# A change to a kernel

A Trainium2 kernel in raw Bass. Each change is traced through the code before it is run; then its result is given, and at the end why.

## The inputs

From the reference program:

~~~python
kernel_name = 'mk_macaron_d2_jaxref_r4_c2dba2'
~~~

The reference program's inputs, by name, type and shape:

~~~text
L0_attn_x: float32 [2, 2048, 256]
L0_attn_Wq: float32 [256, 256]
L0_attn_Wk: float32 [256, 256]
L0_attn_Wv: float32 [256, 256]
L0_attn_Wo: float32 [256, 256]
L0_attn_Wa: float32 [256, 16]
L0_attn_ba: float32 [16]
L0_attn_Wb: float32 [256, 16]
L0_attn_bb: float32 [16]
L0_attn_Wgd: float32 [256, 128]
L0_attn_Wgu: float32 [128, 256]
L0_attn_rms_w: float32 [16, 16]
L0_attn_qcw: float32 [256, 4]
L0_attn_qcb: float32 [256]
L0_attn_kcw: float32 [256, 4]
L0_attn_kcb: float32 [256]
L0_attn_vcw: float32 [256, 4]
L0_attn_vcb: float32 [256]
L0_ffn_gate_w: float32 [8, 256]
L0_ffn_gate_b: float32 [8]
L0_ffn_expert_w: float32 [8, 256, 256]
L0_ffn_expert_b: float32 [8, 256]
L1_attn_Wq: float32 [256, 256]
L1_attn_bq: float32 [256]
L1_attn_Wk: float32 [256, 256]
L1_attn_bk: float32 [256]
L1_attn_Wv: float32 [256, 256]
L1_attn_bv: float32 [256]
L1_attn_Wo: float32 [256, 256]
L1_attn_bo: float32 [256]
L1_attn_Whel: float32 [16, 64, 16]
L1_attn_bhel: float32 [16, 64]
L1_ffn_prototypes: float32 [32, 256]
L1_ffn_B: float32 [32, 16, 256]
L1_ffn_A: float32 [32, 256, 16]
L1_ffn_bias: float32 [32, 256]
L1_ffn_temp: float32 []
~~~

## The kernel

This version passes the check below. Parts that the changes do not touch are left out, as marked.

~~~python
import math
from contextlib import ExitStack
import concourse.bass as bass
# ... lines 4 to 9 stand in the diff
AX = mybir.AxisListType
P = 128
B = 2
T = 2048
N = B * T
D = 256
CT = D // P
BLK = 512
NBLK = N // BLK
X_PIECES = 4
LN_EPS = 1e-5
PRODUCTS = ((0, 0), (0, 1), (1, 0))
LOG_EXP_SET = "natural_log_exp_and_others"
class Scope:
    def __init__(self, nc, stage):
        self.nc, self.stage, self.stack, self.semaphores = nc, stage, ExitStack(), []
    def __enter__(self):
        return self
    def __exit__(self, *error):
        if self.semaphores:
# ... lines 30 to 32 left out
    def sb(self, name, shape, dtype=F32):
        return self.stack.enter_context(self.nc.sbuf_tensor(f"{self.stage}_{name}", shape, dtype))
    def ps(self, name, shape, dtype=F32):
        return self.stack.enter_context(self.nc.psum_tensor(f"{self.stage}_{name}", shape, dtype))
    def sem(self, name):
        self.semaphores.append(self.nc.alloc_semaphore(f"{self.stage}_{name}"))
        return self.semaphores[-1]
def tokens(i, size=BLK):
    return bass.ds(i * size, size)
def over_tiles(ap, tiles):
    return ap.unsqueeze(1).broadcast_to([ap.shape[0], tiles, ap.shape[1]])
def load_constants(nc, c, dram):
    loaded = nc.alloc_semaphore("constants_loaded")
    c["x_loaded"] = [nc.alloc_semaphore(f"x_loaded{piece}") for piece in range(X_PIECES)]
    with nc.Block() as block:
        @block.sync
        def _(sp):
            for name in ("mean_matrix", "identity", "head_sum"):
                sp.dma_start(c[name][:], dram[name]).then_inc(loaded, 16)
            for piece in range(X_PIECES):
                at = tokens(piece, N // X_PIECES)
# ... lines 54 to 58 left out
def layer_norm(nc, c, stage, xn, sums, parts=None, x_loaded=None):
    x, mean_matrix = c["x"], c["mean_matrix"]
    SLOTS = 4
    with Scope(nc, stage) as s:
        mean = s.ps("mean", [P, 2, BLK])
        var = s.ps("var", [P, 2, BLK])
        centred = s.sb("centred", [P, SLOTS, CT, BLK])
        squares = s.sb("squares", [P, SLOTS, CT, BLK])
        log_var = s.sb("log_var", [P, 2, BLK])
        rstd = s.sb("rstd", [P, 2, BLK])
        mean_ready, centred_ready, squares_ready = s.sem("mean_ready"), s.sem("centred_ready"), s.sem("squares_ready")
        var_ready, log_ready, rstd_ready, normed = s.sem("var_ready"), s.sem("log_ready"), s.sem("rstd_ready"), s.sem("normed")
        high_ready = s.sem("high_ready")
        with nc.Block() as block:
            @block.tensor
            def _(pe):
                for n in range(NBLK + 2):
# ... lines 76 to 83 left out
                    if n >= 2:
                        m = n - 2
                        pe.wait_ge(squares_ready, m + 1)
                        if m >= 2:
                            pe.wait_ge(log_ready, m - 1)
                        for tile in range(CT):
                            mm = nc.tensor.matmul(var[:, m % 2], mean_matrix[:], squares[:, m % SLOTS, tile], start=tile == 0, stop=tile == CT - 1)
                        mm.then_inc(var_ready, 1)
            @block.scalar
            def _(act):
                nc.scalar.preload_act_table_set(LOG_EXP_SET)
                for n in range(NBLK + 4):
                    if n < NBLK:
# ... lines 97 to 99 left out
                        nc.scalar.activation(squares[:, n % SLOTS], centred[:, n % SLOTS], ACT.Square).then_inc(squares_ready, 1)
                    if 2 <= n < NBLK + 2:
                        m = n - 2
                        act.wait_ge(var_ready, m + 1)
                        nc.scalar.activation(log_var[:, m % 2], var[:, m % 2], ACT.Ln, bias=c["ln_eps"][:, 0:1]).then_inc(log_ready, 1)
                        act.wait_ge(log_ready, m + 1)
                        if m >= 2:
                            act.wait_ge(normed, (m - 1) * CT)
                        nc.scalar.activation(rstd[:, m % 2], log_var[:, m % 2], ACT.Exp, scale=-0.5).then_inc(rstd_ready, 1)
                    if n >= 4 and parts is not None:
                        m = n - 4
                        act.wait_ge(normed, (m + 1) * CT)
                        nc.scalar.activation(parts[:, 0, :, tokens(m)], xn[:, :, tokens(m)], ACT.Copy).then_inc(high_ready, 1)
            @block.vector
            def _(dve):
                for n in range(NBLK + 5 if parts is not None else NBLK + 3):
                    if n < NBLK:
# ... lines 117 to 119 left out
                        nc.vector.tensor_tensor(centred[:, n % SLOTS], x[:, :, tokens(n)], over_tiles(mean[:, n % 2], CT), ALU.subtract
# ... lines 121 to 141 left out
def gated_experts(nc, c, dram, stage, x_loaded=None):
    E = dram["gate_w"].shape[2]
    x = c["x"]
    with Scope(nc, stage) as s:
# ... lines 146 to 153 left out
        bias = expert[:, :, CT * D:]
# ... lines 155 to 160 left out
        chosen = s.sb("chosen", [P, B, E])
# ... lines 162 to 169 left out
        high_ready, rest_ready = s.sem("high_ready"), s.sem("rest_ready")
        pre_ready, hidden_ready, added = s.sem("pre_ready"), s.sem("hidden_ready"), s.sem("added")
        SLOTS = 4
        PER_EXPERT = NBLK * CT
        CREDIT = 2 * PER_EXPERT
        with nc.Block() as block:
# ... lines 176 to 207 left out
            def _(act):
                for b in range(B):
                    act.wait_ge(gate_step, 5)
                    nc.scalar.activation(powers[:, b], logits[:, b], ACT.Exp,
                                         bias=minus_max[:, b:b + 1]).then_inc(powers_ready, 1)
# ... lines 213 to 217 left out
                def gelus(pair, last):
                    for k in range(2 * PER_EXPERT):
# ... lines 220 to 223 left out
                        nc.scalar.activation(hidden[:, k % SLOTS], pre[:, k % SLOTS], ACT.Gelu,
                                             bias=bias[:, k // PER_EXPERT, k % CT:k % CT + 1]
# ... lines 226 to 279 left out
def prototype_mixture(nc, c, dram, stage, result=None):
    NP = dram["proto_rows"].shape[0]
    RANK = dram["proto_B"].shape[2] // NP
    RT = NP * RANK // P
    TILES = N // P
    PER_BLK = BLK // P
    x = c["x"]
    with Scope(nc, stage) as s:
# ... lines 288 to 299 left out
        bias = s.sb("bias", [NP, D])
        spread = s.sb("spread", [NP, NP * RANK])
        numbers = s.sb("numbers", [P, NP])
        squares = s.sb("squares", [P, 2, CT, BLK])
# ... lines 304 to 306 left out
        which = s.sb("which", [P, TILES, 8], U32)
# ... lines 308 to 321 left out
        turned = s.ps("turned", [P, 2, BLK])
# ... lines 323 to 325 left out
        loaded, table_step = s.sem("loaded"), s.sem("table_step")
        squares_ready, d2_ready, clamped_ready, dist_ready = s.sem("squares_ready"), s.sem("d2_ready"), s.sem("clamped_ready"), s.sem("dist_ready")
        turned_ready, route_step, ratio_ready, picked_ready = s.sem("turned_ready"), s.sem("route_step"), s.sem("ratio_ready"), s.sem("picked_ready")
        mix_turned_ready, mix_ready = s.sem("mix_turned_ready"), s.sem("mix_ready")
        stored = s.sem("stored")
# ... lines 331 to 335 left out
        CREDIT = 4
        with nc.Block() as block:
# ... lines 338 to 347 left out
            def turn_distances(pe, n):
                pe.wait_ge(dist_ready, n + 1)
                for k in range(PER_BLK):
                    tile = n * PER_BLK + k
                    half, at = divmod(tile * NP, BLK)
                    mm = nc.tensor.transpose(turned[:, half, at:at + NP], dist[:, tile * P:(tile + 1) * P], c["identity"][0:NP, 0:NP])
# ... lines 354 to 375 left out
                        mm = nc.tensor.transpose(mix_turned[0:NP, n % 2, k * P:(k + 1) * P], picked[:, 0, n * PER_BLK + k], c["identity"][:])
# ... lines 377 to 428 left out
            def _(act):
                for n in range(NBLK + 1):
                    if n < NBLK:
                        if n >= 2:
                            act.wait_ge(d2_ready, n - 1)
                        nc.scalar.activation(squares[:, n % 2], xn[:, :, tokens(n)], ACT.Square).then_inc(squares_ready, 1)
# ... lines 435 to 438 left out
                for table, parts in TABLES:
                    nc.scalar.activation(parts[:, 0], table[:], ACT.Copy).then_inc(tables_high, 1)
                nc.scalar.activation(spread_exact[:], spread[:], ACT.Copy).then_inc(tables_high, 1)
                act.wait_ge(route_step, 2 + 2 * TILES)
                nc.scalar.activation(ratio[:], gap[:], ACT.Exp).then_inc(ratio_ready, 1)
                for n in range(NBLK):
                    act.wait_ge(mix_turned_ready, n + 1)
                    nc.scalar.activation(mix_parts[:, 0, tokens(n)], mix_turned[0:NP, n % 2], ACT.Copy).then_inc(mix_high_ready, 1)
                act.sem_inc(wide_ready, AHEAD)
                with act.Fori(0, NBLK // 2) as pair:
                    for k in range(2 * RT):
# ... lines 450 to 452 left out
                        nc.scalar.activation(wide[:, k % 2], wide_sum[:, k % 2], ACT.Copy).then_inc(wide_ready, 1)
                        act.wait_ge(low_ready, count + 1 + AHEAD)
                        act.wait_ge(used, count + 1)
                        nc.scalar.activation(low_parts[:, 0, k % 4], low[:, k % 2], ACT.Copy).then_inc(low_high_ready, 1)
            @block.vector
            def _(dve):
# ... lines 459 to 470 left out
                for n in range(NBLK):
                    dve.wait_ge(d2_ready, n + 1)
                    nc.vector.tensor_scalar(dist[:, tokens(n)], d2[0:NP, n % 2], p2[:, 0:1], 0.0, ALU.add, ALU.max).then_inc(clamped_ready, 1)
                dve.wait_ge(turned_ready, NBLK)
                nc.vector.tensor_scalar(scores[:].rearrange("p t n -> p (t n)"), turned[:].rearrange("p a b -> p (a b)"),
# ... lines 476 to 482 left out
                nc.vector.tensor_tensor(gap[:], top[:, :, 1], top[:, :, 0], ALU.subtract).then_inc(route_step, 1)
                done = 2 + 2 * TILES
                dve.wait_ge(route_step, done)
                nc.vector.tensor_copy(whichf[:], which[:]).then_inc(route_step, 1)
                dve.wait_ge(ratio_ready, 1)
                nc.vector.tensor_scalar(share[:, 1], ratio[:], 1.0, None, ALU.add).then_inc(route_step, 1)
                dve.wait_ge(route_step, done + 2)
                nc.vector.reciprocal(share[:, 0], share[:, 1]).then_inc(route_step, 1)
                dve.wait_ge(route_step, done + 3)
                nc.vector.tensor_scalar(share[:, 0], share[:, 0], 0.5, None, ALU.mult).then_inc(route_step, 1)
                dve.wait_ge(route_step, done + 4)
                nc.vector.tensor_tensor(share[:, 1], share[:, 0], ratio[:], ALU.mult).then_inc(route_step, 1)
                for rank in range(2):
                    nc.vector.tensor_tensor(picked[:, rank], numbers[:].unsqueeze(1).broadcast_to([P, TILES, NP]),
                                            whichf[:, :, rank:rank + 1].broadcast_to([P, TILES, NP]), ALU.is_equal).then_inc(route_step, 1)
                dve.wait_ge(route_step, done + 7)
                for rank in range(2):
                    nc.vector.tensor_tensor(picked[:, rank], picked[:, rank],
                                            share[:, rank].unsqueeze(2).broadcast_to([P, TILES, NP]), ALU.mult).then_inc(route_step, 1)
                dve.wait_ge(route_step, done + 9)
                nc.vector.tensor_tensor(picked[:, 0], picked[:, 0], picked[:, 1], ALU.add).then_inc(picked_ready, 1)
                for n in range(NBLK):
                    dve.wait_ge(mix_high_ready, n + 1)
                    nc.vector.tensor_tensor(mix_parts[:, 1, tokens(n)], mix_turned[0:NP, n % 2], mix_parts[:, 0, tokens(n)], ALU.subtract
                                            ).then_inc(mix_ready, 1)
                dve.sem_inc(low_ready, AHEAD)
                dve.sem_inc(used, CREDIT)
                dve.sem_inc(added, CT)
                dve.sem_inc(low_rest_ready, AHEAD)
                with dve.Fori(0, NBLK // 2) as pair:
                    for k in range(2 * RT + 1):
# ... lines 514 to 518 left out
                        if k > 0 and k % RT == 0:
                            n = pair * 2 + k // RT - 1
                            dve.wait_ge(used, (n + 1) * RT + CREDIT)
                            for o in range(CT):
                                nc.vector.tensor_tensor(x[:, o, tokens(n)], x[:, o, tokens(n)], out[:, o], ALU.add).then_inc(added, 1)
HEADS = 16
HD = D // HEADS
HX = 64
PAIRS = HX // 2
BH = B * HEADS
QG = P // PAIRS
QT = T // P
LOGIT_SCALE = 1.0 / 64
DOT_SCALE = 8.0
MAX_ROW = HX + 3 * HD
V_SCALE = 16.0
PROB_SCALE = 256.0
ONES = 2 * HD
V_COLS = ONES + 1
def project_qkv(nc, c, dram, stage, xn, qk, v):
    with Scope(nc, stage) as s:
        w_qk = s.sb("w_qk", [P, 2, CT, D])
        w_v = s.sb("w_v", [P, CT, D])
        b_qk = s.sb("b_qk", [P, 2, CT])
        b_v = s.sb("b_v", [P, D])
        v_sum = s.sb("v_sum", [P, 2, D])
        high = s.sb("high", [P, 2, T], F16)
        rest = s.sb("rest", [P, 2, T], F16)
        acc = s.ps("acc", [P, 4, BLK])
        loaded, acc_ready, qk_ready, v_ready = s.sem("loaded"), s.sem("acc_ready"), s.sem("qk_ready"), s.sem("v_ready")
        high_ready, rest_ready, v_step = s.sem("high_ready"), s.sem("rest_ready"), s.sem("v_step")
# ... lines 550 to 555 stand in the diff
                for tile, table in ((w_qk, "att_w_qk"), (w_v, "att_w_v"), (b_qk, "att_b_qk"), (b_v, "att_b_v")):
                    sp.dma_start(tile[:], dram[table]).then_inc(loaded, 16)
                for r in range(len(steps) // HALF):
                    w, tile, n = steps[r * HALF]
                    rows = w * BH * HD + (n // HALF) * D + tile * P
                    sp.wait_ge(rest_ready, (r + 1) * HALF)
                    sp.dma_start(dram["att_dot"][0, rows:rows + P], high[:, r % 2]).then_inc(stored[r % 2], 16)
                    sp.dma_start(dram["att_dot"][1, rows:rows + P], rest[:, r % 2]).then_inc(stored[r % 2], 16)
                for slot in range(2):
                    sp.wait_ge(stored[slot], len(steps) // HALF * 16)
            @block.tensor
            def _(pe):
                pe.wait_ge(loaded, 64)
                for k, (w, tile, n) in enumerate(steps):
                    if k >= 4:
                        pe.wait_ge(qk_ready, k - 3)
                    for t in range(CT):
                        mm = nc.tensor.matmul(acc[:, k % 4], w_qk[:, w, t, tile * P:(tile + 1) * P], xn[:, t, tokens(n)],
                                              start=t == 0, stop=t == CT - 1)
                    mm.then_inc(acc_ready, 1)
                for i in range(N // P):
                    k = len(steps) + i
                    if i < 4:
                        pe.wait_ge(qk_ready, k - 3)
                    else:
                        pe.wait_ge(v_ready, i - 3)
                    for t in range(CT):
                        mm = nc.tensor.matmul(acc[:, k % 4, 0:D], xn[:, t, i * P:(i + 1) * P], w_v[:, t], start=t == 0, stop=t == CT - 1)
                    mm.then_inc(acc_ready, 1)
            @block.scalar
# ... lines 586 to 592 stand in the diff
                for k, (w, tile, n) in enumerate(steps):
                    r, at = divmod(k, HALF)
                    scale = 1.0 if w else DOT_SCALE
# ... lines 596 to 605 stand in the diff
                    nc.vector.tensor_tensor(v_sum[:, i % 2], acc[:, k % 4, 0:D], b_v[:], ALU.add).then_inc(v_ready, 1)
                    by_head = v_sum[:, i % 2].rearrange("p (h d) -> p h d", h=HEADS)
                    columns = v[:, i // QT * HEADS:(i // QT + 1) * HEADS, i % QT]
                    dve.wait_ge(v_ready, i + 1)
                    nc.vector.tensor_scalar(columns[:, :, 0:HD], by_head, V_SCALE, None, ALU.mult).then_inc(v_step, 1)
                    dve.wait_ge(v_step, 2 * i + 1)
                    nc.vector.scalar_tensor_tensor(columns[:, :, HD:ONES], by_head, V_SCALE, columns[:, :, 0:HD],
# ... lines 613 to 745 stand in the diff
        WIDE = 64
        q = s.sb("q", [P, SLOTS, 2, T], F16)
        k = s.sb("k", [P, SLOTS, 2, T], F16)
        probs = s.sb("probs", [P, 4, T // 2])
        high = s.sb("high", [P, 4, T // 2], F16)
        rest = s.sb("rest", [P, 4, T // 2], F16)
        v_head = s.sb("v_head", [P, SLOTS, QT, WIDE], F16)
        maxima = s.sb("maxima", [P, QT * 4])
        tile_max = s.sb("tile_max", [P, QT])
        shift_row = s.sb("shift_row", [QT, P], F16)
        out_copy = s.sb("out_copy", [P, 2, BLK])
        scores = s.ps("scores", [P, 2, T // 2])
        peek = s.ps("peek", [P, 2, BLK])
        out = s.ps("out", [P, 2, BLK])
        ones_ready = s.sem("ones_ready")
        loaded = [s.sem(f"loaded{slot}") for slot in range(SLOTS)]
        shift_stored = [s.sem(f"shift_stored{slot}") for slot in range(SLOTS)]
        out_stored = [s.sem(f"out_stored{half}") for half in range(2)]
        v_ready, peek_ready, peek_read = s.sem("v_ready"), s.sem("peek_ready"), s.sem("peek_read")
        max_step, shift_turned, shift_row_ready = s.sem("max_step"), s.sem("shift_turned"), s.sem("shift_row_ready")
        scores_ready, probs_ready, high_ready = s.sem("scores_ready"), s.sem("probs_ready"), s.sem("high_ready")
        rest_a_ready, rest_b_ready, weighed, out_copied = s.sem("rest_a_ready"), s.sem("rest_b_ready"), s.sem("weighed"), s.sem("out_copied")
        STEPS = 2 * QT
# ... lines 769 to 777 left out
        W_CREDIT, H_CREDIT, R_CREDIT, K_CREDIT, O_CREDIT = 2 * STEPS, 4, 4, 2, 2
# ... lines 779 to 786 left out
        with nc.Block() as block:
            @block.sync
            def _(sp):
                hel, dot = dram["att_hel"], dram["att_dot"]
                def load(quad, slot):
                    head = quad * SLOTS + slot
                    at_q, at_k = bass.ds(head * PAIRS, PAIRS), bass.ds(head * PAIRS + BH * PAIRS, PAIRS)
                    for parity in range(2):
                        rows = slice(parity * PAIRS, (parity + 1) * PAIRS)
                        more_rows = slice(HX + parity * PAIRS, HX + (parity + 1) * PAIRS)
                        for tile, rows_of, number, source in (
                                (q, rows, 0, hel[0, parity, at_q]), (k, rows, 0, hel[0, parity, at_k]),
                                (q, rows, 1, hel[0, parity, at_q]), (k, rows, 1, hel[1, parity, at_k]),
                                (q, more_rows, 1, hel[1, parity, at_q]), (k, more_rows, 1, hel[0, parity, at_k])):
                            sp.dma_start(tile[rows_of, slot, number], source).then_inc(loaded[slot], 16)
                    for part, (q_part, k_part) in enumerate(((0, 0), (0, 1), (1, 0))):
                        rows = slice(HX + part * HD, HX + (part + 1) * HD)
                        sp.dma_start(q[rows, slot, 0], dot[q_part, bass.ds(head * HD, HD)]).then_inc(loaded[slot], 16)
                        sp.dma_start(k[rows, slot, 0], dot[k_part, bass.ds(head * HD + BH * HD, HD)]).then_inc(loaded[slot], 16)
# ... lines 806 to 809 left out
                def store_out(quad, slot, half):
                    head = quad * SLOTS + slot
                    sp.wait_ge(out_copied, head * 2 + half + 1 + O_CREDIT)
                    for j in (1, 0):
                        queries = tokens(half * 2 + j)
                        for part in range(2):
                            sp.dma_start(dram["att_o"][part, bass.ds(head * HD, HD), queries], out_copy[j * WIDE + part * HD:j * WIDE + (part + 1) * HD, half]
                                         ).then_inc(out_stored[half], 16)
                        sp.dma_start(dram["att_sum"][bass.ds(head, 1), queries], out_copy[j * WIDE + ONES:j * WIDE + V_COLS, half]).then_inc(out_stored[half], 16)
                def follow(quad, slot, last):
                    if exists(last, slot, 3):
                        sp.wait_ge(scores_ready, (quad * SLOTS + slot) * STEPS + 1)
# ... lines 822 to 830 left out
                with sp.Fori(0, QUADS - 1) as quad:
# ... lines 832 to 835 left out
                for half in range(2):
                    sp.wait_ge(out_stored[half], BH * 96 + 1)
            @block.gpsimd
            def _(pool):
                for slot in range(SLOTS):
                    nc.gpsimd.memset(v_head[:, slot, :, V_COLS:], 0.0)
                pool.sem_inc(rest_b_ready, R_CREDIT)
                with pool.Fori(0, QUADS) as quad:
                    for slot in range(SLOTS):
                        head = quad * SLOTS + slot
                        pool.wait_ge(weighed, (head + 1) * STEPS)
                        nc.gpsimd.tensor_copy(v_head[:, slot, :, 0:V_COLS], v[:, bass.ds(head, 1)].squeeze(1)).then_inc(v_ready, 1)
                        for step in range(STEPS):
                            pool.wait_ge(high_ready, head * STEPS + step + 1 + H_CREDIT)
                            pool.wait_ge(rest_a_ready, head * STEPS + step + R_CREDIT)
                            nc.gpsimd.tensor_tensor(rest[:, step % 4, SPLIT:], probs[:, step % 4, SPLIT:], high[:, step % 4, SPLIT:],
                                                    ALU.subtract).then_inc(rest_b_ready, 1)
            @block.tensor
            def _(pe):
                def peek_scores(quad, slot, numbers):
                    head = quad * SLOTS + slot
                    for m in numbers:
                        tile, blk = divmod(m, 4)
# ... lines 859 to 866 left out
                    nc.tensor.transpose(out[0:QT, 0, 0:P], tile_max[:], c["identity"][:]).then_inc(shift_turned, 1)
                def score(quad, slot, step):
                    half, tile = divmod(step, QT)
# ... lines 870 to 878 left out
                def weigh(quad, slot, step):
                    half, tile = divmod(step, QT)
# ... lines 881 to 997 left out
def project_out(nc, c, dram, stage):
    x = c["x"]
    ROWS = P // BH
    with Scope(nc, stage) as s:
# ... lines 1002 to 1004 left out
        inv = s.sb("inv", [P, CT, N])
        parts = s.sb("parts", [P, 2, CT, N])
        acc = s.ps("acc", [P, 2, CT, BLK])
        sums_loaded, inverted, inv_stored, tables_loaded = s.sem("sums_loaded"), s.sem("inverted"), s.sem("inv_stored"), s.sem("tables_loaded")
        inv_loaded, loaded = ([s.sem(f"{name}{b}") for b in range(B)] for name in ("inv_loaded", "loaded"))
        whole, att_ready, acc_ready, added = s.sem("whole"), s.sem("att_ready"), s.sem("acc_ready"), s.sem("added")
        with nc.Block() as block:
# ... lines 1012 to 1044 left out
            def _(dve):
                def add(n):
# ... lines 1047 to 1065 left out
def helical_attention(nc, c, dram, stage):
    dram["att_dot"] = nc.dram_tensor("att_dot", (2, 2 * BH * HD, T), F16, kind="Internal").ap()
    dram["att_hel"] = nc.dram_tensor("att_hel", (2, 2, 2 * BH * PAIRS, T), F16, kind="Internal").ap()
# ... lines 1069 to 1071 left out
    with Scope(nc, stage) as s:
        v = s.sb("v", [P, BH, QT, V_COLS], F16)
        with Scope(nc, f"{stage}_prepare") as prepare:
            qk = prepare.sb("qk", [P, CT, 2, N])
# ... lines 1076 to 1087 left out
SPAN = 64
CHUNK = 8
CHUNKS = SPAN // CHUNK
# ... lines 1091 to 1094 left out
DECAY = Q_IN + CHUNK * HD
RECORD = DECAY + 1
def delta_gates(nc, c, dram, stage, xn):
    with Scope(nc, stage) as s:
# ... lines 1099 to 1105 left out
        acc = s.ps("acc", [P, 2, BLK])
        acc_down = s.ps("acc_down", [P, 2, BLK])
        acc_up = s.ps("acc_up", [P, 2, CT, BLK])
        loaded, ab_sum, ab_ready, ab_clipped = s.sem("loaded"), s.sem("ab_sum"), s.sem("ab_ready"), s.sem("ab_clipped")
        down_sum, down_ready, up_sum, gate_ready, stored = s.sem("down_sum"), s.sem("down_ready"), s.sem("up_sum"), s.sem("gate_ready"), s.sem("stored")
# ... lines 1111 to 1165 left out
def delta_projections(nc, c, dram, stage, xn, qkv):
    with Scope(nc, stage) as s:
# ... lines 1168 to 1170 left out
        acc = s.ps("acc", [P, 4, BLK])
        loaded, zeroed, acc_ready, pre_ready, first_tap_done, tap_done, silu_done = (
            s.sem("loaded"), s.sem("zeroed"), s.sem("acc_ready"), s.sem("pre_ready"), s.sem("first_tap_done"), s.sem("tap_done"), s.sem("silu_done"))
        rounds = [(w, tile) for w in range(3) for tile in range(CT)]
        PER_ROUND = (TAPS - 1) * B
        HALF = NBLK // B
        with nc.Block() as block:
# ... lines 1178 to 1194 left out
            def _(act):
                def silu(r):
                    w, tile = rounds[r]
                    for b in range(B):
                        act.wait_ge(tap_done, r * PER_ROUND + (TAPS - 2) * B + b + 1)
                        part = qkv[:, w, tile, b * T:(b + 1) * T]
                        nc.scalar.activation(part, part, ACT.Silu, bias=taps[:, w, tile, TAPS:TAPS + 1]).then_inc(silu_done, 1)
                act.wait_ge(zeroed, 1)
                for r in range(len(rounds)):
                    if r >= 2:
                        act.wait_ge(tap_done, (r - 1) * PER_ROUND)
                    for n in range(NBLK):
# ... lines 1207 to 1209 left out
                        if n % HALF == HALF - 1:
# ... lines 1211 to 1213 left out
                            nc.scalar.activation(qkv[:, w, tile, b * T:(b + 1) * T], pre[:, r % 2, b, 0:T], ACT.Copy,
                                                 scale=taps[:, w, tile, 0:1]).then_inc(first_tap_done, 1)
# ... lines 1216 to 1219 left out
            def _(dve):
                nc.vector.memset(pre[:, :, :, 0:TAPS - 1], 0.0).then_inc(zeroed, 1)
                for r, (w, tile) in enumerate(rounds):
                    for tap in range(1, TAPS):
                        for b in range(B):
                            part = qkv[:, w, tile, b * T:(b + 1) * T]
# ... lines 1226 to 1231 left out
def delta_normalise(nc, c, dram, stage, qkv):
    with Scope(nc, stage) as s:
        squares = s.sb("squares", [P, 2, BLK])
        log_sq = s.sb("log_sq", [P, 2, BLK])
        inv = s.sb("inv", [P, 2, BLK])
        sums = s.ps("sums", [P, 2, BLK])
        squares_ready, sums_ready, log_ready, inv_ready, unit_ready = (
            s.sem("squares_ready"), s.sem("sums_ready"), s.sem("log_ready"), s.sem("inv_ready"), s.sem("unit_ready"))
        negated, stored = s.sem("negated"), s.sem("stored")
        steps = [(w, tile, n) for w in range(2) for tile in range(CT) for n in range(NBLK)]
        with nc.Block() as block:
# ... lines 1243 to 1281 left out
            def _(dve):
                for tile in range(CT):
                    nc.vector.tensor_scalar(qkv[:, 2, tile], qkv[:, 2, tile], -1.0, None, ALU.mult).then_inc(negated, 1)
                for k, (w, tile, n) in enumerate(steps):
                    dve.wait_ge(inv_ready, k + 1)
                    part = qkv[:, w, tile, tokens(n)]
                    nc.vector.scalar_tensor_tensor(part, inv[:, k % 2], 1e6, part, ALU.min, ALU.mult).then_inc(unit_ready, 1)
def delta_chunks(nc, c, dram, stage, number):
    PARTS = P // BH
    RUNS = T // SPAN // PARTS // 2
    N_CHUNKS = RUNS * CHUNKS
    C = CHUNK
    with Scope(nc, stage) as s:
# ... lines 1295 to 1303 left out
        loaded, zeroed, terms_ready, terms_read, g_step = s.sem("loaded"), s.sem("zeroed"), s.sem("terms_ready"), s.sem("terms_read"), s.sem("g_step")
        own_ready, own_read = s.sem("own_ready"), s.sem("own_read")
        solve_step, copied, pool_done, dve_done = s.sem("solve_step"), s.sem("copied"), s.sem("pool_done"), s.sem("dve_done")
        stored = [s.sem(f"stored{slot}") for slot in range(2)]
        rows = [(run, w, t) for run in range(RUNS) for w in range(2) for t in range(C) if w == 1 or t >= 1]
# ... lines 1309 to 1313 left out
        SLOTS = 4
# ... lines 1315 to 1417 left out
def delta_recurrence(nc, c, dram, stage):
    C = CHUNK
    LANES = 2
    JL = JQ // LANES
    with Scope(nc, stage) as s:
# ... lines 1423 to 1435 left out
        loaded = [s.sem(f"loaded{slot}") for slot in range(2)]
        stored = [s.sem(f"stored{slot}") for slot in range(2)]
# ... lines 1438 to 1440 left out
        ROUNDS = T // SPAN
# ... lines 1442 to 1449 left out
        with nc.Block() as block:
            @block.sync
            def _(sp):
                def load(pair, slot):
                    for b in range(B):
                        half = slice(b * P // B, (b + 1) * P // B)
# ... lines 1456 to 1459 left out
                def store(pair, slot):
                    sp.wait_ge(o_ready, (pair * 2 + slot + 1) * CHUNKS + O_CREDIT)
                    for b in range(B):
                        half = slice(b * P // B, (b + 1) * P // B)
# ... lines 1464 to 1566 left out
        squares = s.sb("squares", [P, 2, CT, BLK])
        log_sq = s.sb("log_sq", [P, 2, CT, BLK])
        inv = s.sb("inv", [P, 2, CT, BLK])
        sums = s.ps("sums", [P, 2, CT, BLK])
        acc = s.ps("acc", [P, 2, CT, BLK])
        tables_loaded, loaded = s.sem("tables_loaded"), [s.sem(f"loaded{b}") for b in range(B)]
        eps_ready, squares_ready, sums_ready, log_ready, inv_ready, step_done, acc_ready, added = (
            s.sem("eps_ready"), s.sem("squares_ready"), s.sem("sums_ready"), s.sem("log_ready"), s.sem("inv_ready"),
            s.sem("step_done"), s.sem("acc_ready"), s.sem("added"))
# ... lines 1576 to 1645 left out
        dram[name] = nc.dram_tensor(name, (B, T // SPAN, D, SPAN), F32, kind="Internal").ap()
# ... lines 1647 to 1657 left out
    for part in range(2):
# ... lines 1659 to 1666 left out
            "identity": s.sb("identity", [P, P]),
# ... lines 1668 to 1731 left out
    arrays, dram = {}, {}
    for name, a in lay_out({k: np.asarray(v) for k, v in inputs.items()}).items():
        arrays[f"in_{name}"] = a
        dram[name] = nc.dram_tensor(f"in_{name}", a.shape, mybir.dt.from_np(a.dtype), kind="ExternalInput").ap()
# ... lines 1736 to 1739 left out
~~~

## The check

Each version is built for the chip and then run in the instruction-level simulator with its race detector on. The run must end, and the outputs must be finite and agree with the reference within bounds. A version can fail by a data race, a semaphore race, a deadlock, NaN or inf, wrong values, a read of memory that it has not written, or a refusal by the build. The simulator fills memory that was never written with NaN and refuses most reads of bytes that still belong to an earlier tile.

## Change 1, to the kernel above

~~~diff
--- before.py
+++ after.py
@@ -4,6 +4,7 @@
 from concourse import mybir
 F32 = mybir.dt.float32
 F16 = mybir.dt.float16
+BF16 = mybir.dt.bfloat16
 U32 = mybir.dt.uint32
 ALU = mybir.AluOpType
 ACT = mybir.ActivationFunctionType
@@ -550,6 +551,10 @@
         stored = [s.sem(f"stored{slot}") for slot in range(2)]
         steps = [(w, tile, n) for w in range(2) for tile in range(CT) for n in range(NBLK)]
         HALF = NBLK // B
+        def natural(ap):
+            return ap.rearrange("p (c u) -> p u c", c=2)
+        def split_tokens(ap):
+            return ap.rearrange("p (u c) -> p u c", c=2)
         with nc.Block() as block:
             @block.sync
             def _(sp):
@@ -586,7 +591,7 @@
             def _(act):
                 for k, (w, tile, n) in enumerate(steps):
                     act.wait_ge(acc_ready, k + 1)
-                    nc.scalar.activation(qk[:, tile, w, tokens(n)], acc[:, k % 4], ACT.Identity,
+                    nc.scalar.activation(natural(qk[:, tile, w, tokens(n)]), split_tokens(acc[:, k % 4]), ACT.Identity,
                                          bias=b_qk[:, w, tile:tile + 1]).then_inc(qk_ready, 1)
             @block.vector
             def _(dve):
@@ -596,10 +601,11 @@
                     dve.wait_ge(qk_ready, k + 1)
                     if r >= 2:
                         dve.wait_ge(stored[r % 2], r // 2 * 32)
-                    nc.vector.tensor_scalar(high[:, r % 2, tokens(at)], qk[:, tile, w, tokens(n)], scale, None, ALU.mult).then_inc(high_ready, 1)
+                    nc.vector.tensor_scalar(split_tokens(high[:, r % 2, tokens(at)]), natural(qk[:, tile, w, tokens(n)]), scale, None, ALU.mult
+                                            ).then_inc(high_ready, 1)
                     dve.wait_ge(high_ready, k + 1)
-                    nc.vector.scalar_tensor_tensor(rest[:, r % 2, tokens(at)], qk[:, tile, w, tokens(n)], scale,
-                                                   high[:, r % 2, tokens(at)], ALU.mult, ALU.subtract).then_inc(rest_ready, 1)
+                    nc.vector.scalar_tensor_tensor(split_tokens(rest[:, r % 2, tokens(at)]), natural(qk[:, tile, w, tokens(n)]), scale,
+                                                   split_tokens(high[:, r % 2, tokens(at)]), ALU.mult, ALU.subtract).then_inc(rest_ready, 1)
                 for i in range(N // P):
                     k = len(steps) + i
                     dve.wait_ge(acc_ready, k + 1)
@@ -613,133 +619,154 @@
                                                    ALU.mult, ALU.subtract).then_inc(v_step, 1)
                 nc.vector.memset(v[:, :, :, ONES], V_SCALE)
 def helical_features(nc, c, dram, stage, qk):
+    ACC = 3
+    COMBOS = CT * 2 * 2
+    PART_ROWS = (0, 32, 64)
+    K_ROWS = PART_ROWS[-1] + COMBOS
+    STEPS = T // BLK
+    ROUNDS = 2 * CT * 2
+    HALF = BLK // 2
+    blocks = [(group, w, b, n) for group in range(2 * CT) for w in range(2) for b in range(B) for n in range(STEPS)]
     with Scope(nc, stage) as s:
         w_hel = s.sb("w", [P, CT, 2, 2, P])
-        bias = s.sb("bias", [P, CT, 2, 2])
-        raw = s.sb("raw", [P, 2, 2, BLK])
-        squares = s.sb("squares", [P, 2, 2, BLK])
+        bias = s.sb("bias", [P, COMBOS])
+        bias_part = s.sb("bias_part", [K_ROWS, 2, P], BF16)
+        bias_left = s.sb("bias_left", [K_ROWS, 2, P])
+        bias_rows = s.sb("bias_rows", [K_ROWS, P], BF16)
+        chosen = s.sb("chosen", [K_ROWS, COMBOS, BLK], BF16)
+        squares = s.sb("squares", [P, 2, BLK])
         norm_sq = s.sb("norm_sq", [P, 2, BLK])
         log_sq = s.sb("log_sq", [P, 2, BLK])
         inv = s.sb("inv", [P, 2, BLK])
         unit = s.sb("unit", [P, 2, 2, BLK])
         high = s.sb("high", [P, B, 2, 2, T // 2], F16)
         rest = s.sb("rest", [P, B, 2, 2, T // 2], F16)
-        acc = s.ps("acc", [P, 2, 2, BLK])
-        loaded, acc_ready, raw_ready, squares_ready = s.sem("loaded"), s.sem("acc_ready"), s.sem("raw_ready"), s.sem("squares_ready")
-        norm_ready, log_ready, inv_ready, unit_ready = s.sem("norm_ready"), s.sem("log_ready"), s.sem("inv_ready"), s.sem("unit_ready")
-        high_ready, rest_ready = s.sem("high_ready"), s.sem("rest_ready")
+        acc = s.ps("acc", [P, ACC, 2, BLK])
+        more_squares = s.ps("more_squares", [P, 2, BLK])
+        loaded, bias_loaded, bias_turned, bias_step, cleared, chosen_ready = (
+            s.sem("loaded"), s.sem("bias_loaded"), s.sem("bias_turned"), s.sem("bias_step"), s.sem("cleared"), s.sem("chosen_ready"))
+        acc_ready, squares_ready, norm_ready, log_ready = s.sem("acc_ready"), s.sem("squares_ready"), s.sem("norm_ready"), s.sem("log_ready")
+        inv_ready, unit_ready, high_ready, rest_ready = s.sem("inv_ready"), s.sem("unit_ready"), s.sem("high_ready"), s.sem("rest_ready")
         stored = [s.sem(f"stored{b}") for b in range(B)]
-        CREDIT = 2
-        STEPS = T // BLK
-        ROUNDS = 2 * CT * 2
-        def number(group, w, b, n):
-            return ((w + group * 2) * B + b) * STEPS + n
+        turned = more_squares[0:K_ROWS, 0, 0:P]
+        BIAS_STEPS = 10
+        def by_parity(ap):
+            return ap.rearrange("p i (c u) -> p i c u", c=2)
+        def choose(row):
+            at = slice(row, row + COMBOS)
+            return chosen[at], c["identity"][at, at].unsqueeze(2).broadcast_to([COMBOS, COMBOS, BLK])
         with nc.Block() as block:
             @block.sync
             def _(sp):
+                sp.dma_start(bias[:], dram["att_hel_b"].rearrange("p t h c -> p (t h c)")).then_inc(bias_loaded, 16)
                 sp.dma_start(w_hel[:], dram["att_hel_w"]).then_inc(loaded, 16)
-                sp.dma_start(bias[:], dram["att_hel_b"]).then_inc(loaded, 16)
-                for group in range(2 * CT):
-                    with sp.Fori(0, 2) as w:
-                        for b in range(B):
-                            sp.wait_ge(rest_ready, number(group, w, b, STEPS) + CREDIT)
-                            rows = bass.ds((w * B + b) * (HEADS * PAIRS) + group * P, P)
-                            for parity in range(2):
-                                for part, tile in ((0, high), (1, rest)):
-                                    sp.dma_start(dram["att_hel"][part, parity, rows].rearrange("r (i u) -> r i u", i=2),
-                                                 tile[:, b, :, parity]).then_inc(stored[b], 16)
+                for k, (group, w, b, n) in enumerate(blocks):
+                    if n == STEPS - 1:
+                        sp.wait_ge(rest_ready, k + 1)
+                        rows = slice((w * B + b) * (HEADS * PAIRS) + group * P, (w * B + b) * (HEADS * PAIRS) + (group + 1) * P)
+                        for parity in range(2):
+                            for part, tile in ((0, high), (1, rest)):
+                                sp.dma_start(dram["att_hel"][part, parity, rows].rearrange("r (i u) -> r i u", i=2),
+                                             tile[:, b, :, parity]).then_inc(stored[b], 16)
                 for b in range(B):
-                    sp.wait_ge(stored[b], ROUNDS * 64 + 1)
+                    sp.wait_ge(stored[b], ROUNDS * 64)
             @block.tensor
             def _(pe):
-                pe.wait_ge(loaded, 32)
-                for group in range(2 * CT):
+                pe.wait_ge(bias_loaded, 16)
+                for row in PART_ROWS:
+                    nc.tensor.matmul(turned[row:row + COMBOS], bias[:], c["identity"][:], start=True, stop=True).then_inc(bias_turned, 1)
+                pe.wait_ge(loaded, 16)
+                pe.wait_ge(bias_step, BIAS_STEPS)
+                pe.wait_ge(chosen_ready, 3)
+                for k, (group, w, b, n) in enumerate(blocks):
                     tile, half = divmod(group, 2)
-                    with pe.Fori(0, 2) as w:
-                        for b in range(B):
-                            for n in range(STEPS):
-                                k = number(group, w, b, n)
-                                pe.wait_ge(raw_ready, k * 2 + 2)
-                                pe.wait_ge(squares_ready, k * 2 + 2)
-                                for comp in range(2):
-                                    mm = nc.tensor.matmul(acc[:, n % 2, comp], w_hel[:, tile, half, comp],
-                                                          qk[:, tile].rearrange("p w n -> p (w n)")[:, bass.ds(w * N + b * T + n * BLK, BLK)],
-                                                          start=True, stop=True)
-                                mm.then_inc(acc_ready, 1)
+                    if k >= ACC:
+                        pe.wait_ge(unit_ready, k - ACC + 1)
+                    for comp in range(2):
+                        nc.tensor.matmul(acc[:, k % ACC, comp], w_hel[:, tile, half, comp], qk[:, tile, w, tokens(b * STEPS + n)], start=True, stop=False)
+                        mm = nc.tensor.matmul(acc[:, k % ACC, comp], bias_rows[:], chosen[:, group * 2 + comp], start=False, stop=True)
+                    mm.then_inc(acc_ready, 1)
             @block.scalar
             def _(act):
+                def square(k):
+                    act.wait_ge(acc_ready, k + 1)
+                    if k >= 2:
+                        act.wait_ge(norm_ready, k - 1)
+                    else:
+                        act.wait_ge(bias_step, BIAS_STEPS)
+                    nc.scalar.activation(squares[:, k % 2], acc[:, k % ACC, 0], ACT.Square).then_inc(squares_ready, 1)
+                    nc.scalar.activation(more_squares[:, k % 2], acc[:, k % ACC, 1], ACT.Square).then_inc(squares_ready, 1)
+                def inverse_length(k):
+                    act.wait_ge(norm_ready, k + 1)
+                    nc.scalar.activation(log_sq[:, k % 2], norm_sq[:, k % 2], ACT.Ln).then_inc(log_ready, 1)
+                    act.wait_ge(log_ready, k + 1)
+                    if k >= 2:
+                        act.wait_ge(unit_ready, k - 1)
+                    nc.scalar.activation(inv[:, k % 2], log_sq[:, k % 2], ACT.Exp, scale=-0.5).then_inc(inv_ready, 1)
                 nc.scalar.preload_act_table_set(LOG_EXP_SET)
-                act.sem_inc(raw_ready, 2 * CREDIT)
-                act.sem_inc(squares_ready, 2 * CREDIT)
-                act.sem_inc(log_ready, CREDIT)
-                def squares_and_raw(group, w, b, n):
-                    tile, half = divmod(group, 2)
-                    k = number(group, w, b, n)
-                    act.wait_ge(acc_ready, k + 1)
-                    act.wait_ge(norm_ready, k + 1)
-                    for comp in range(2):
-                        nc.scalar.activation(squares[:, n % 2, comp], acc[:, n % 2, comp], ACT.Square,
-                                             bias=bias[:, tile, half, comp:comp + 1]).then_inc(squares_ready, 1)
-                    act.wait_ge(unit_ready, k + 1)
-                    for comp in range(2):
-                        nc.scalar.activation(raw[:, n % 2, comp], acc[:, n % 2, comp], ACT.Identity,
-                                             bias=bias[:, tile, half, comp:comp + 1]).then_inc(raw_ready, 1)
-                def inverse_length(group, w, b, n):
-                    k = number(group, w, b, n)
-                    act.wait_ge(norm_ready, k + 1 + CREDIT)
-                    nc.scalar.activation(log_sq[:, n % 2], norm_sq[:, n % 2], ACT.Ln).then_inc(log_ready, 1)
-                    act.wait_ge(log_ready, k + 1 + CREDIT)
-                    act.wait_ge(unit_ready, k + 1)
-                    nc.scalar.activation(inv[:, n % 2], log_sq[:, n % 2], ACT.Exp, scale=-0.5).then_inc(inv_ready, 1)
-                for group in range(2 * CT):
-                    with act.Fori(0, 2) as w:
-                        steps = [(b, n) for b in range(B) for n in range(STEPS)]
-                        for at in range(len(steps) + 1):
-                            if at < len(steps):
-                                squares_and_raw(group, w, *steps[at])
-                            if at >= 1:
-                                inverse_length(group, w, *steps[at - 1])
+                act.wait_ge(cleared, 1)
+                nc.scalar.activation(*choose(PART_ROWS[1]), ACT.Copy).then_inc(chosen_ready, 1)
+                for k in range(len(blocks) + 1):
+                    if k < len(blocks):
+                        square(k)
+                    if k >= 1:
+                        inverse_length(k - 1)
             @block.vector
             def _(dve):
-                dve.sem_inc(norm_ready, CREDIT)
-                dve.sem_inc(unit_ready, CREDIT)
-                for b in range(B):
-                    dve.sem_inc(stored[b], 1)
-                def square_sum(group, w, b, n):
-                    k = number(group, w, b, n)
-                    dve.wait_ge(squares_ready, k * 2 + 2 + 2 * CREDIT)
-                    dve.wait_ge(log_ready, k + 1)
-                    nc.vector.tensor_tensor(norm_sq[:, n % 2], squares[:, n % 2, 0], squares[:, n % 2, 1], ALU.add).then_inc(norm_ready, 1)
-                def unit_length(group, w, b, n):
-                    k = number(group, w, b, n)
-                    half_blk = slice(n * BLK // 2, (n + 1) * BLK // 2)
+                def split_bias():
+                    done = 0
+                    nc.vector.memset(chosen[:], 0.0).then_inc(cleared, 1)
+                    nc.vector.memset(bias_rows[:], 0.0).then_inc(bias_step, 1)
+                    done += 1
+                    dve.wait_ge(bias_turned, 3)
+                    for number, row in enumerate(PART_ROWS):
+                        at = slice(row, row + COMBOS)
+                        left = turned[at]
+                        for part in range(number):
+                            nc.vector.tensor_copy(bias_part[at, part], left).then_inc(bias_step, 1)
+                            done += 1
+                            dve.wait_ge(bias_step, done)
+                            nc.vector.tensor_tensor(bias_left[at, part], left, bias_part[at, part], ALU.subtract).then_inc(bias_step, 1)
+                            done += 1
+                            dve.wait_ge(bias_step, done)
+                            left = bias_left[at, part]
+                        nc.vector.tensor_copy(bias_rows[at], left).then_inc(bias_step, 1)
+                        done += 1
+                    assert done == BIAS_STEPS
+                    dve.wait_ge(cleared, 1)
+                    nc.vector.tensor_copy(*choose(PART_ROWS[0])).then_inc(chosen_ready, 1)
+                def square_sum(k):
+                    dve.wait_ge(squares_ready, k * 2 + 2)
+                    if k >= 2:
+                        dve.wait_ge(log_ready, k - 1)
+                    nc.vector.tensor_tensor(norm_sq[:, k % 2], more_squares[:, k % 2], squares[:, k % 2], ALU.add).then_inc(norm_ready, 1)
+                def unit_length(k):
                     dve.wait_ge(inv_ready, k + 1)
-                    dve.wait_ge(rest_ready, k + 1)
-                    nc.vector.scalar_tensor_tensor(unit[:, n % 2], over_tiles(inv[:, n % 2], 2), 1e12, raw[:, n % 2],
+                    if k >= 2:
+                        dve.wait_ge(rest_ready, k - 1)
+                    nc.vector.scalar_tensor_tensor(unit[:, k % 2], over_tiles(inv[:, k % 2], 2), 1e12, acc[:, k % ACC],
                                                    ALU.min, ALU.mult).then_inc(unit_ready, 1)
-                    dve.wait_ge(unit_ready, k + 1 + CREDIT)
-                    if n == 0:
-                        dve.wait_ge(stored[b], (w + group * 2) * 64 + 1)
-                    nc.vector.tensor_copy(high[:, b, :, :, half_blk], unit[:, n % 2].rearrange("p i (u c) -> p i c u", c=2)).then_inc(high_ready, 1)
-                for group in range(2 * CT):
-                    with dve.Fori(0, 2) as w:
-                        steps = [(b, n) for b in range(B) for n in range(STEPS)]
-                        for at in range(len(steps) + 1):
-                            if at < len(steps):
-                                square_sum(group, w, *steps[at])
-                            if at >= 1:
-                                unit_length(group, w, *steps[at - 1])
+                def round_units(k):
+                    group, w, b, n = blocks[k]
+                    dve.wait_ge(unit_ready, k + 1)
+                    if n == 0 and group * 2 + w >= 1:
+                        dve.wait_ge(stored[b], (group * 2 + w) * 64)
+                    nc.vector.tensor_copy(high[:, b, :, :, n * HALF:(n + 1) * HALF], by_parity(unit[:, k % 2])).then_inc(high_ready, 1)
+                split_bias()
+                for k in range(len(blocks) + 1):
+                    if k < len(blocks):
+                        square_sum(k)
+                    if k >= 1:
+                        unit_length(k - 1)
+                        round_units(k - 1)
             @block.gpsimd
             def _(pool):
-                pool.sem_inc(rest_ready, CREDIT)
-                for group in range(2 * CT):
-                    with pool.Fori(0, 2) as w:
-                        for b in range(B):
-                            for n in range(STEPS):
-                                half_blk = slice(n * BLK // 2, (n + 1) * BLK // 2)
-                                pool.wait_ge(high_ready, number(group, w, b, n) + 1)
-                                nc.gpsimd.tensor_tensor(rest[:, b, :, :, half_blk], unit[:, n % 2].rearrange("p i (u c) -> p i c u", c=2),
-                                                        high[:, b, :, :, half_blk], ALU.subtract).then_inc(rest_ready, 1)
+                pool.wait_ge(cleared, 1)
+                nc.gpsimd.tensor_copy(*choose(PART_ROWS[2])).then_inc(chosen_ready, 1)
+                for k, (group, w, b, n) in enumerate(blocks):
+                    pool.wait_ge(high_ready, k + 1)
+                    nc.gpsimd.tensor_tensor(rest[:, b, :, :, n * HALF:(n + 1) * HALF], by_parity(unit[:, k % 2]), high[:, b, :, :, n * HALF:(n + 1) * HALF],
+                                            ALU.subtract).then_inc(rest_ready, 1)
 def head_attention(nc, c, dram, stage, v):
     with Scope(nc, stage) as s:
         SLOTS = 4
~~~

### Trace

1. Hunks in order.
- Header: adds `BF16`.
- `project_qkv`: adds the views `natural` and `split_tokens`. The ScalarE write of `qk` and the VectorE `high` and `rest` ops go through them.
- `helical_features` buffers: `raw` goes. `squares` shrinks. `bias_part`, `bias_left`, `bias_rows` and `chosen` are new in SBUF. PSUM `acc` becomes [P,3,2,BLK] and `more_squares` [P,2,BLK] is new.
- Semaphores: adds `bias_loaded`, `bias_turned`, `bias_step`, `cleared`, `chosen_ready`. Drops `raw_ready` and all credits.
- Loops: the dynamic loops become a flat list `blocks`, with a bias preamble on every compute engine.

2. `qk` layout. `natural` views position c*256+u as (u,c); `split_tokens` views position 2u+c as (u,c). ScalarE therefore puts token 2u+c at c*256+u of its 512 block. VectorE reads through `natural` and writes `high` through `split_tokens`, so `att_dot` keeps natural order, and `rest` subtracts the matching element. In the helical stage, `acc` comes out in (c u) order and `by_parity` splits "p i (c u) -> p i c u". The value at (c,u) is token 2u+c, as the old "(u c)" view gave. The waits `qk_ready, k + 1` and `high_ready, k + 1` remain. The layout closes.

3. Space. `acc` takes 3*2 = 6 banks and `more_squares` 2, in total 8 of 8. `project_qkv` releases its own PSUM through its Scope. In SBUF, per partition: `raw` -8192, `squares` -4096, `chosen` +8192, `bias_part` +512, `bias_left` +1024, `bias_rows` +256. The total falls.

4. Bias transpose. `bias` is [P,8] with index (t*2+h)*2+c, which equals `group * 2 + comp` for group = t*2+h. `matmul(turned[row:row + COMBOS], bias[:], c["identity"][:])` gives bias.T on 8 partitions at 0, 32 and 64. These are three quadrants of bank 0 of `more_squares`, so each `start=True` clears only its own quadrant. The Trainium skill allows output start partitions 0/32/64/96 and lets column tiles share a bank. VectorE waits `bias_turned, 3`. The transpose closes.

5. Bias split count. The memset gives 1, row 0 gives 1, row 32 gives 2+1, row 64 gives 4+1: 10 = `BIAS_STEPS`. Row 0 holds bf16(b), row 32 bf16 of the first remainder, row 64 bf16 of the second, so their sum carries about 24 bits. Each remainder reads `bias_part` after `wait_ge(bias_step, done)`. The first subtraction has one PSUM input, and all starts lie in the same quadrant.

6. Is `bias_rows` ordered against its own memset? `memset(bias_rows[:], 0.0)` is followed by `wait_ge(bias_turned, 3)` and then, for number 0, `tensor_copy(bias_rows[at], left)` on rows 0..7. PE's `bias_turned` depends only on `bias_loaded`, so no semaphore orders these two overlapping writes. Both are on VectorE, a strict FIFO. The Trainium skill warns of read-after-write on one engine, and also says a next op that is not held may start early. It reports no write-after-write loss. The copy also has to wait for a DMA and three matmuls, though that is timing and not order. Rows 32 and 64 come after `bias_step` waits of 3 and more. This pair stays open as a possible data race, if the detector wants a semaphore for two writes on one in-order queue.

7. `chosen`. The memset increments `cleared`; ScalarE (rows 32..39), GpSimd (64..71) and VectorE (0..7) each wait for it. Identity[at, at] broadcast over 512 sets `chosen[row+j, j]` to 1. The three ranges are disjoint and PE waits for all 3 increments. Rows between the parts are zero in both `chosen` and `bias_rows`, so the K=72 contraction reads no unwritten byte. GpSimd touches only SBUF here.

8. Accumulation. In each bank, `w_hel` with `start=True, stop=False` and then `bias_rows` with `start=False, stop=True` cover the same 128x512 region. The first clears the bits and sets them, so the second adds. Both bf16 operands match each other; the first pair is fp32. Output is fp32 PSUM. The result is w·x + b, as the old activations formed it.

9. Bank `acc`, k=0: PE writes banks 0,1. ScalarE squares comp 0 into SBUF and comp 1 into `more_squares[0]`, having waited `bias_step, 10`, so VectorE is finished with `turned`. VectorE reads acc only after `inv_ready, 1`, which follows both squares through norm and log. At k=3, PE waits `unit_ready, 1` before reusing slot 0. At k=63 it waits 61, which is unit 60, in the same slot. No two engines meet in an acc bank.

10. `more_squares` and `squares`: k=2 waits `norm_ready, 1`, so VectorE has read slot 0. While ScalarE writes bank 0 for k=2, VectorE may read bank 1 for k=1: different banks. ScalarE's first write to bank 1 also waits for `bias_step`. `norm_sq` at k waits `log_ready, k-1`, so the Ln of k-2 is done. `inv` waits for unit k-2. `log_sq`: Ln(k) follows `norm_ready, k+1`, issued by VectorE after unit k-2 waited for Exp k-2.

11. `unit` at k waits `rest_ready, k-1`; GpSimd's rest of k-2 is done, and that followed `high_ready`, so both readers have ended. The `round_units` read waits `unit_ready, k+1`. `over_tiles(inv)` is from SBUF and `acc[:, k % ACC]` is the only PSUM input.

12. Stores. 64 blocks; a (group,w) round has 4 DMAs per b, hence 64. For group 1, w 0, n 0, VectorE waits 2*64 = 128, the two earlier rounds. The last round waits 7*64, and SP finally waits 8*64 = 512. GpSimd's `rest` write follows that through `high_ready`. All waits are full totals.

13. Progress. ScalarE in iteration k issues square k and then inverse k-1; VectorE issues square_sum k and then unit k-1. Inverse k-1 needs norm k-1 and unit k-3; PE k needs unit k-3, made in VectorE iteration k-2, which needs only acc k-2. At the start, VectorE's memset of `chosen` needs nothing, so ScalarE's and GpSimd's copies proceed and PE gets 3. The last trip, k=64, issues only inverse, unit and round 63. There is no cycle.

14. Weighing. Layout, values, space, PSUM slots and stores close. What remains is step 6, the same-queue overwrite of `bias_rows` rows 0..7, a possible race that VectorE's in-order queue probably orders. The riskiest cross-engine access is PE's reuse of an `acc` slot, closed by `pe.wait_ge(unit_ready, k - ACC + 1)`. The forecast is a pass, with a data race as the alternative.

Verdict before the run: it passes the check (chance of passing: 71 in 100).

### Result

The version failed with a data race.

~~~text
RaceCondition: Single-core race (core 0)
WRITE(att_hel_bias_rows) without proper synchronization with prior op WRITE(att_hel_bias_rows) which is DVE instruction #4441, but this WRITE is only synchronized with DVE instructions through #4439.
Prior Instruction I-9645 : DVE Memset out=[dt.uint32@att_hel_bias_rows_set:[[64, 72], [1, 64]]] mode=Const constant=0  update:S[att_hel_bias_step]++1
Current Instruction I-9647 : DVE TensorCopy wait:S[att_hel_bias_turned]>=3 out=[dt.bfloat16@att_hel_bias_rows_set:[[128, 8], [1, 128]]] in=[dt.float32@att_hel_more_squares_set:[[1024, 8], [1, 128]]]  update:S[att_hel_bias_step]++1
~~~

## Trying a fix

Step 6 found it: prior I-9645 is the DVE memset of all 72 partitions of `bias_rows`, current I-9647 the copy to 8 of them. The copy waits only for `bias_turned` at 3, from PE; it must also wait for the memset's `bias_step` increment.

~~~diff
--- before.py
+++ after.py
@@ -719,4 +719,5 @@
                     nc.vector.memset(bias_rows[:], 0.0).then_inc(bias_step, 1)
                     done += 1
+                    dve.wait_ge(bias_step, done)
                     dve.wait_ge(bias_turned, 3)
                     for number, row in enumerate(PART_ROWS):
~~~

At the new wait `done` is 1, the memset's own increment, so the copy to rows 0..7 follows the finished memset. The later copies already wait for 3 or more. No increment is added, so the total stays at `BIAS_STEPS`, and the memset needs nothing from the wait, which excludes a deadlock. The remaining risk is a later fault hidden until now, such as the fp32 and bf16 matmuls that share one accumulation; the loops' recounted waits show none. Chance of passing: 85 in 100.

The patched version passed the check.

The run confirms that a wait on the memset's own increment closes the race, and that the mixed fp32 and bf16 accumulation passes the check; it does not show what two such writes do on a chip, where the patched version was not run. The patch cures the fault. It gives up only the chance of the row 0 copy starting before the memset has finished, and keeps the whole change.

## Why change 1 failed

Two overlapping VectorE writes with no drain between them need a wait that orders them: that rule comes from the message, for which queue order does not count. The two matmuls of one accumulation in step 8 write one bank with no wait between them and passed in the patched version, so the rule does not extend to TensorE's writes of PSUM from one row tile. Before the change `bias_rows` did not exist, so no such pair had to be ordered.

For a chip the matter is unclear. The Trainium skill measures stale VectorE reads after VectorE writes with no wait between them; this pair is two writes, and the check runs in the simulator.

The trace in hindsight. Step 6 saw the exact pair and left it open; step 14 then discounted it with "VectorE's in-order queue probably orders". Strict FIFO was taken as completion order without support, although step 6 itself cited that an instruction which is not held may start early.

The printed code pointed the other way. The splitting loop has `dve.wait_ge(bias_step, done)`, the copy over rows 0 to 7 of `chosen` has `dve.wait_ge(cleared, 1)` after its memset, and `project_qkv` waits on `high_ready` between two VectorE ops. A certain missing edge should have outranked a guess about the queue, and so put the forecast well below 71.

Of the steps that decide the rest, 5, 8, 9 and 12 hold: 10 bias steps, the second matmul adding to the first, 61 for the PE wait at k=63, and 512 for the final store wait.

To carry over. When two VectorE instructions write the same bytes, such as a memset of a whole buffer and a copy over part of it, look between them for a wait that cannot pass before the first has finished, such as one on its own increment. A wait on another engine's semaphore counts only if the increments it needs are themselves ordered after the first write.
